# Transformer block with relative-position attention, MLP and a Fourier-domain channel filter

A Trainium2 kernel in Tile, and a series of changes to it. Each change is traced through the code, then its result is given.

The kernel handles 2304 tokens of a 48 by 48 grid with 768 channels, and most of its work is tiled in groups of 384 tokens. Attention is first computed without a row maximum; a flag built from `sums` and `inverse` selects a general softmax under `tc.If(safe < 1)` where that is not safe. The MLP makes three passes over 768 tokens, and `rows_forward` transforms image rows on PE and stores the spectrum to the DRAM tiles `z1`. Fourteen `Unit` objects then go through `columns`, `first`, `second` and `back` as a software pipeline that fills `z2`, and `rows_back` loads `z2`, transforms back, adds `x1` and stores `out`. The scheduler derives waits from tile accesses and slot releases, while `tc.manual_schedule` keeps PE instructions in the order of the code.

## The inputs

The reference program's inputs, by name, type and shape:

~~~text
x: float32 [1, 48, 48, 768]
L0_conv_qkv_w: float32 [768, 2304]
L0_conv_qkv_b: float32 [2304]
L0_conv_proj_w: float32 [768, 768]
L0_conv_proj_b: float32 [768]
L0_conv_rel_pos_h: float32 [95, 64]
L0_conv_rel_pos_w: float32 [95, 64]
L0_conv_ln1_g: float32 [768]
L0_conv_ln1_b: float32 [768]
L0_conv_ln2_g: float32 [768]
L0_conv_ln2_b: float32 [768]
L0_conv_mlp_w1: float32 [768, 3072]
L0_conv_mlp_b1: float32 [3072]
L0_conv_mlp_w2: float32 [3072, 768]
L0_conv_mlp_b2: float32 [768]
L1_conv_w1: float32 [2, 8, 96, 96]
L1_conv_b1: float32 [2, 8, 96]
L1_conv_w2: float32 [2, 8, 96, 96]
L1_conv_b2: float32 [2, 8, 96]
~~~

## The kernel

This version passes the check below. Parts that the changes do not touch are left out, as marked.

~~~python
from contextlib import ExitStack
from functools import partial
import concourse.bass as bass
import concourse.tile as tile
from concourse import mybir
from concourse.bass import ds, ts
from concourse._compat import with_exitstack
F32 = mybir.dt.float32
F32R = mybir.dt.float32r
I32 = mybir.dt.int32
AF = mybir.ActivationFunctionType
ALU = mybir.AluOpType
AX = mybir.AxisListType
PSUM = bass.MemoryType.PSUM
DRAM = bass.MemoryType.DRAM
P = 128
HW = 48
T = HW * HW
NT = T // P
C = 768
NC = C // P
HD = 64
SG = 768
FF = 4 * C
FCH = 256
TB = 768
G = 384
NB = 8
BS = C // NB
CH = C // 2
KW = HW // 2 + 1
LAM = 0.01
LOW = -3.0e38
BIG = 1.0e15
V_LN1G, V_LN1B, V_LN2G, V_LN2B, V_QB, V_KB, V_VB, V_B1 = 0, 6, 12, 18, 24, 30, 36, 42
V_N = V_B1 + FF // P
# ... lines 37 to 62 left out
):
    nc = tc.nc
    def balanced_copy(i, dst, src):
        if i % 2:
            nc.scalar.copy(dst, src)
        else:
            nc.vector.tensor_copy(dst, src)
    const = ctx.enter_context(tc.tile_pool(name="const", bufs=1))
    ident = const.tile([P, P], F32, name="ident")
    nc.sync.dma_start(out=ident, in_=c_ident)
    vec = const.tile([P, V_N], F32, name="vec")
    nc.sync.dma_start(out=vec, in_=vecs)
    eps = const.tile([P, 1], F32, name="eps")
    nc.vector.memset(eps, 1e-5)
    ones = const.tile([P, P], F32, name="ones")
    nc.vector.memset(ones, 1.0)
    def col(i):
        return vec[:, i : i + 1]
    dram = ctx.enter_context(tc.tile_pool(name="scratch", bufs=1, space=DRAM))
    z1 = [dram.tile([HW * 2 * KW, CH], F32, name=f"z1_{k}") for k in range(2)]
    z2 = [dram.tile([HW * 2 * KW, CH], F32, name=f"z2_{k}") for k in range(2)]
    q_d = [dram.tile([P, T], F32, name=f"q_d{i}") for i in range(NC)]
    k_d = [dram.tile([P, T], F32, name=f"k_d{i}") for i in range(NC)]
    v_d = dram.tile([T, C], F32, name="v_d")
    oT = dram.tile([C, T], F32, name="oT")
    big1 = ctx.enter_context(tc.tile_pool(name="big1", bufs=1))
    main = big1.tile([P, NT * C], F32, name="main")
    x1 = main.rearrange("p (t c) -> p t c", t=NT)
    shared = big1.tile([P, NC * TB + 9 * G], F32, name="shared")
    xt = shared[:, : NC * TB].rearrange("p (c t) -> p c t", c=NC)
    xs = shared[:, NC * TB :].rearrange("p (k c t) -> p k c t", k=3, c=3)
    def normalise(pool, src, hat=None, made=None):
        stats = pool.tile([P, 2, 6], F32, name="stats")
        for i in range(2):
            nc.vector.bn_stats(stats[:, i, :], src[:, ts(i, C // 2)])
        mv = pool.tile([P, 2], F32, name="mv")
        nc.vector.bn_aggr(mv, stats.rearrange("p a b -> p (a b)"))
        rstd = pool.tile([P, 1], F32, name="rstd")
        nc.scalar.activation(rstd, mv[:, 1:2], AF.Sqrt, bias=eps)
        nc.vector.reciprocal(rstd, rstd)
        if hat is None:
            hat = pool.tile([P, C], F32, name="hat", bufs=4)
        last = nc.vector.tensor_scalar(hat, src, mv[:, 0:1], rstd, ALU.subtract, ALU.mult)
        if made is not None:
            made.append(last)
        return hat
    def transposed(psum, hats, dst, g, gcol, bcol, tag):
        for c in range(NC):
            tp = psum.tile([P, G], F32, name="tp", tag=tag)
            for i, hat in enumerate(hats):
                nc.tensor.transpose(tp[:, ts(i, P)], hat[:, ts(c, P)], ident)
            if c % 2:
                nc.scalar.activation(
                    dst[:, c, ts(g, G)], tp, AF.Identity, bias=col(bcol + c), scale=col(gcol + c)
                )
            else:
                nc.vector.tensor_scalar(
                    dst[:, c, ts(g, G)], tp, col(gcol + c), col(bcol + c), ALU.mult, ALU.add
                )
    def left(eng, a11, a12, a21, a22, s):
        eng.tensor_tensor(s[0], a21, a22, ALU.add)
        eng.tensor_tensor(s[1], s[0], a11, ALU.subtract)
        eng.tensor_tensor(s[2], a12, s[1], ALU.subtract)
        eng.tensor_tensor(a21, a11, a21, ALU.subtract)
    def right(eng, b11, b12, b21, b22, t):
        eng.tensor_tensor(t[0], b12, b11, ALU.subtract)
        eng.tensor_tensor(t[1], b22, t[0], ALU.subtract)
        eng.tensor_tensor(t[2], b21, t[1], ALU.subtract)
        eng.tensor_tensor(b12, b22, b12, ALU.subtract)
    def sums_of_tokens(xt, xs, piece=None):
        b11, b12, b21, b22 = (xt[:, ds(3 * i, 3), ts(j, G)] for i in range(2) for j in range(2))
        t1, t2, t4 = (xs[:, i] for i in range(3))
        steps = ((t1, b12, b11), (t2, b22, t1), (t4, b21, t2), (b12, b22, b12))
        for i, (dst, a, b) in enumerate(steps):
            if piece is None or piece == min(i, 2):
                nc.vector.tensor_tensor(dst, a, b, ALU.subtract)
    def parts_of_tokens(xt, xs, at=slice(None)):
        blocks = [xt[:, ds(3 * i, 3), ts(j, G)] for i, j in ((0, 0), (1, 0), (0, 1), (1, 1))]
        return [a[:, :, at] for a in (*blocks, *(xs[:, i] for i in range(3)))]
    blocks = x.rearrange("(a h b w) c -> a b h w c", h=8, b=3, w=16)
    def by_rows(a):
        return a.rearrange("p (h b w) -> p b h w", h=8, b=3, w=16)
    def by_blocks(a):
        return a.rearrange("p (b h w) -> p b h w", h=8, b=3, w=16)
    with ExitStack() as flag_scope:
        flag_pool = flag_scope.enter_context(tc.tile_pool(name="flag", bufs=1))
        sums = flag_pool.tile([P, NC * (T // G)], F32, name="sums")
        inverse = flag_pool.tile([P, G], F32, name="inverse")
        nc.vector.memset(inverse, 0.0)
        col_parts = flag_pool.tile([P, 2 * T], F32, name="col_parts")
        col_hi, col_lo = (col_parts[:, ts(i, T)].bitcast(F32R) for i in range(2))
        pw = col_parts.rearrange("p (c f) -> p c f", c=NC)
        with ExitStack() as att:
            cst = att.enter_context(tc.tile_pool(name="att_const", bufs=1))
            relT = cst.tile([P, 2, 2, 112], F32, name="relT")
            select = cst.tile([P, 2, P], F32R, name="select")
            r_pool = att.enter_context(tc.tile_pool(name="att_r", bufs=2))
            b_pool = att.enter_context(tc.tile_pool(name="att_b", bufs=3))
            banks = []
            def small_banks(psum, n):
                banks[:] = [psum.tile([P, G], F32, name=f"small{i}") for i in range(n)]
                for bank in banks:
                    nc.vector.memset(bank, 0.0)
            def small_bank():
                banks.append(banks.pop(0))
                return banks[-1]
            copies = [0]
            def two_parts(hi, lo, src):
                both = shared[:, ds(3 * T + (copies[0] % 2) * G, G)]
                copies[0] += 1
                dims = {f"x{i}": k for i, k in enumerate(src.shape[1:])}
                names = " ".join(dims)
                both = both.rearrange(f"p ({names}) -> p {names}", **dims)
                nc.scalar.copy(both, src)
                nc.scalar.copy(hi, src)
                nc.vector.tensor_tensor(lo, both, hi.bitcast(F32), ALU.subtract)
            heads = {}
            def fetch_values(pr):
                nc.sync.dma_start(
                    out=heads[pr][2], in_=v_d[:, ts(pr, P)].rearrange("(k p) f -> p k f", p=P)
                )
            def fetch(pr, pool=None):
                if pool is None:
                    three = [shared[:, ts(i, T)] for i in range(3)]
                else:
                    three = [pool.tile([P, T], F32, name=name) for name in ("qT", "kT", "v")]
                qT, kT, v = three
                nc.sync.dma_start(out=qT, in_=q_d[pr])
                nc.sync.dma_start(out=kT, in_=k_d[pr])
                heads[pr] = qT, kT, v.rearrange("p (k f) -> p k f", k=NT)
# ... lines 193 to 210 left out
            def relative(pr, c):
# ... lines 212 to 221 left out
                row_hi = r_pool.tile([P, G], F32R, name="row_hi")
                row_lo = r_pool.tile([P, G], F32R, name="row_lo")
                two_parts(row_hi, row_lo, hp)
                terms = b_pool.tile([P, 3, 3, G], F32R, name="terms")
# ... lines 226 to 239 left out
            def constants():
                nc.vector.memset(relT, 0.0)
                for j in range(2):
                    nc.sync.dma_start(out=relT[ts(j, 64), j], in_=rel)
                nc.vector.tensor_scalar(relT, relT, HD**0.5, None, ALU.mult)
                raw = shared[:, ds(3 * T + 2 * G, 2 * P)].rearrange("p (a k) -> p a k", a=2)
                for j in range(2):
                    nc.sync.dma_start(out=raw[ts(j, 64)], in_=c_select)
                nc.vector.tensor_copy(select, raw)
            def queries_keys_values(qkv):
                size = 0
                def view(*shape):
                    nonlocal size
                    n = 1
                    for k in shape:
                        n *= k
                    size += n
                    a = main[:, ds(size - n, n)]
                    if len(shape) == 2:
                        return a.rearrange("p (a b) -> p a b", b=shape[1])
                    return a.rearrange("p (a b c) -> p a b c", b=shape[1], c=shape[2])
                xt, xs = view(NC, TB), view(3, 3, G)
                pairs = [(view(NC, 2, P), view(3, 3, P)) for _ in range(2)]
                wpool = qkv.enter_context(tc.tile_pool(name="qkv_w", bufs=1))
                stage = qkv.enter_context(tc.tile_pool(name="qkv_out", bufs=7))
                upool = qkv.enter_context(tc.tile_pool(name="qkv_u", bufs=2))
                ln1 = qkv.enter_context(tc.tile_pool(name="ln1", bufs=3))
                psum = qkv.enter_context(tc.tile_pool(name="ps_qkv", bufs=1, space=PSUM))
                small_banks(qkv.enter_context(tc.tile_pool(name="ps_q", bufs=1, space=PSUM)), 2)
                wv = wpool.tile([P, NC, C], F32, name="wv")
                wvs = wpool.tile([P, 3, 3, CH], F32, name="wvs")
                def weights_of_values(k):
                    nc.sync.dma_start(
                        out=wv[:, :, ts(k, CH)],
                        in_=qkv_w[:, ds(2 * C + k * CH, CH)].rearrange("(c p) f -> p c f", p=P),
                    )
                    if k == 0:
                        return
                    left(
                        nc.gpsimd, wv[:, 0:3, :CH], wv[:, 3:6, :CH], wv[:, 0:3, CH:], wv[:, 3:6, CH:],
                        [wvs[:, i] for i in range(3)],
                    )
                def weights_of(pr, slot, behind=None):
                    w, ws = pairs[slot]
                    for i in range(2):
# ... lines 285 to 288 left out
                        if behind is not None:
                            tc.add_manual_dep(
# ... lines 291 to 302 left out
                def arrive(g):
                    x3 = b_pool.tile([P, 3, C], F32, name="x3", tag="terms")
                    for i in range(3):
                        nc.sync.dma_start(out=x3[:, i], in_=blocks[g, i])
                    arrived[g] = x3
                normalised = []
                def normal(t):
                    x3 = arrived[t // 3]
                    normalise(ln1, x3[:, t % 3], x3[:, t % 3], normalised)
                def channels_first(g):
                    x3 = arrived[g]
                    for c0 in range(0, NC, 2):
                        tp = [psum.tile([P, G], F32, name=f"m{c0 % 4 + j}") for j in range(2)]
# ... lines 316 to 328 left out
                def seven(product):
                    bank = [psum.tile([P, G], F32, name=f"m{i}") for i in range(4)]
                    def made(i, k, first):
                        product(bank[i], k, first)
                        return bank[i]
                    m1 = upool.tile([P, G], F32, name="m1")
                    nc.scalar.copy(m1, made(0, 1, True))
                    u = upool.tile([P, G], F32, name="u")
                    nc.vector.tensor_tensor(u, made(1, 6, True), m1, ALU.add)
                    u7 = upool.tile([P, G], F32, name="u7")
# ... lines 339 to 343 left out
                def queries_and_keys(p, pr, w, ws):
# ... lines 345 to 350 left out
                    }
                    def product(bank, k, first):
                        a, b = pairs_of[k]
                        for c in range(3):
                            nc.tensor.matmul(
                                bank, a[:, c, :], b[:, c, :], start=(first and c == 0),
                                stop=(c == 2), skip_group_check=not first,
                            )
                    for i, j, bank, other in seven(product):
                        bias = col((V_QB, V_KB)[i - 1] + pr)
                        o = stage.tile([P, G], F32, name="o")
# ... lines 362 to 368 left out
                def values(p, i):
# ... lines 370 to 377 left out
                    }
                    def product(bank, k, first):
                        a, b = pairs_of[k]
                        for c in range(3):
                            nc.tensor.matmul(
                                bank, a[:, c, :], b[:, c, :], start=(first and c == 0),
                                stop=(c == 2), skip_group_check=not first,
                            )
                    for k, j, bank, other in seven(product):
                        o = stage.tile([P, G], F32, name="o")
# ... lines 388 to 437 left out
            with tc.manual_schedule(engines={mybir.EngineType.PE, mybir.EngineType.SP}):
                with ExitStack() as qkv:
                    queries_keys_values(qkv)
                psum = att.enter_context(tc.tile_pool(name="ps_att", bufs=1, space=PSUM))
                small_banks(psum, 1)
                kv_b = att.enter_context(tc.tile_pool(name="att_kv_b", bufs=1))
                o_pool = att.enter_context(tc.tile_pool(name="att_o", bufs=2))
                kv = [None, kv_b]
                exps = main.rearrange("p (n j q) -> p n j q", n=18, j=2)
                RUN = 9
                def scores(pr, c, kt, p):
                    qT, kT = heads[pr][:2]
                    a, b = divmod(kt, 3)
                    sp = psum.tile([P, 2, 512], F32, name="sp", bufs=3)
# ... lines 452 to 464 left out
                def products(op, v, kt0, ps, first):
                    for i in range(first, first + 3):
                        for j in range(2):
                            nc.tensor.matmul(
                                op[ts(j, 64)], v[:, kt0 + i, ts(j, 64)], ps[i][:, j, :],
                                start=(kt0 + i == 0), stop=(kt0 + i == NT - 1),
                            )
                def set_aside(op):
                    ot = o_pool.tile([P, G], F32, name="ot")
                    nc.scalar.copy(ot, op)
                    return ot
                def finish(pr, c, acc, ot):
# ... lines 477 to 482 left out
                    rden = o_pool.tile([P, G], F32, name="rden", bufs=1)
# ... lines 484 to 490 left out
                    o = o_pool.tile([P, G], F32, name="o")
# ... lines 492 to 494 left out
                runs = [(pr, c, u) for pr in range(NC) for c in range(T // G) for u in range(2)]
                waiting = done = op = acc = None
                for n, (pr, c, u) in enumerate(runs):
                    if (c, u) == (1, 0) and pr < NC - 1:
# ... lines 499 to 503 left out
                    if u == 0:
                        acc = o_pool.tile([P, 2, G], F32, name="acc")
# ... lines 506 to 526 left out
                    for i in range(3):
                        if waiting and i:
                            products(*waiting, 3 * (i - 1))
                        if i < len(small):
# ... lines 531 to 535 left out
                    if u == 0:
                        op = psum.tile([P, G], F32, name="op")
                    else:
                        done_acc = acc
                    waiting = (op, heads[pr][2], RUN * u, made)
                for i in (0, 3, 6):
                    products(*waiting, i)
                finish(*runs[-1][:2], acc, set_aside(waiting[0]))
        ln2 = flag_scope.enter_context(tc.tile_pool(name="ln2", bufs=4))
        for i in range(4):
            ln2.tile([P, C], F32, name="hat")
        pj = flag_scope.enter_context(tc.tile_pool(name="proj", bufs=6))
        def residual(t):
            nc.sync.dma_start(out=x1[:, t, :], in_=x[ts(t, P), :])
            nc.gpsimd.tensor_tensor(x1[:, t, :], x1[:, t, :], pb, ALU.add)
        def outputs(t, og=None):
            if og is None:
                og = pj.tile([P, NC, P], F32, name="og")
            nc.sync.dma_start(out=og, in_=oT[:, ts(t, P)].rearrange("(c p) t -> p c t", p=P))
            return og
        def projected(psum, t, og):
            for k in range(2):
                pp = psum.tile([P, CH], F32, name="pp", tag="o")
                for c in range(NC):
                    nc.tensor.matmul(
                        pp, og[:, c, :], pw[:, c, ts(k, CH)], start=(c == 0), stop=(c == NC - 1)
                    )
                half = x1[:, t, ts(k, CH)]
                nc.vector.tensor_tensor(half, pp, half, ALU.add)
        EARLY = NT // 2
        with tc.tile_pool(name="ps_flag", bufs=1, space=PSUM) as psum, tc.tile_pool(
            name="ps_early", bufs=2, space=PSUM
        ) as psum_early, tc.manual_schedule(engines={mybir.EngineType.PE}):
            early = {t: outputs(t) for t in range(3)}
            pb = pj.tile([P, C], F32, name="pb", bufs=1)
            nc.sync.dma_start(out=pb, in_=proj_b[0, :].partition_broadcast(P))
            b2 = pj.tile([P, C], F32, name="b2_early", bufs=1)
# ... lines 573 to 575 left out
            total = flag_pool.tile([P, 2], F32, name="total")
            nc.vector.tensor_reduce(total[:, 0:1], sums, AX.X, ALU.add)
            nc.vector.tensor_reduce(total[:, 1:2], inverse, AX.X, ALU.add)
            within = flag_pool.tile([P, 2], F32, name="within")
            nc.vector.tensor_scalar(within, total, BIG, None, ALU.is_lt)
            both = flag_pool.tile([P, 1], F32, name="both")
            nc.vector.tensor_tensor(both, within[:, 0:1], within[:, 1:2], ALU.mult)
            for t in range(1, EARLY):
                if t == 2:
                    line = psum.tile([1, P], F32, name="line")
                    nc.tensor.transpose(line, both, ident)
                    all_f = flag_pool.tile([1, 1], F32, name="all_f")
                    nc.vector.tensor_reduce(all_f, line, AX.X, ALU.min)
                    all_i = flag_pool.tile([1, 1], I32, name="all_i")
# ... lines 590 to 596 left out
        with tc.If(safe < 1):
            with ExitStack() as att:
                xnT = main.rearrange("p (c t) -> p c t", c=NC)
                with tc.tile_pool(name="g_ln1", bufs=3) as ln1, tc.tile_pool(
                    name="g_ps_ln1", bufs=2, space=PSUM
                ) as psum:
                    for g in range(T // G):
                        hats = []
                        for i in range(3):
                            xi = ln1.tile([P, C], F32, name="g_xt")
# ... lines 607 to 609 left out
                psum = att.enter_context(tc.tile_pool(name="ps_gen", bufs=2, space=PSUM))
                cst = att.enter_context(tc.tile_pool(name="gen_const", bufs=1))
                w_pool = att.enter_context(tc.tile_pool(name="gen_w", bufs=1))
                q_pool = att.enter_context(tc.tile_pool(name="gen_q", bufs=1))
                p_pool = att.enter_context(tc.tile_pool(name="gen_p", bufs=2))
                s_pool = att.enter_context(tc.tile_pool(name="gen_s", bufs=2))
                relT = cst.tile([HD, 2, 112], F32, name="g_relT")
                nc.sync.dma_start(out=relT, in_=rel)
                kb = cst.tile([P, NC], F32, name="g_kb")
# ... lines 619 to 622 left out
                for pr in range(NC):
                    w3 = []
                    for n, name in enumerate(("g_wq", "g_wk", "g_wv")):
                        w = w_pool.tile([P, NC, P], F32, name=name)
# ... lines 627 to 632 left out
                    vb = w_pool.tile([P, P], F32, name="g_vb")
                    nc.sync.dma_start(out=vb, in_=v_b[0, ts(pr, P)].partition_broadcast(P))
                    for g in range(T // G):
                        kp = psum.tile([P, G], F32, name="g_kp", tag="m")
# ... lines 637 to 649 left out
                    for g in range(T // G):
                        vp = psum.tile([P, 3, P], F32, name="g_vp", tag="m")
# ... lines 652 to 660 left out
                    for sg in range(T // SG):
                        q_aug = [
                            q_pool.tile([112, SG], F32, name=f"q_aug{j}", tag=f"q_aug{j}", bufs=2)
                            for j in range(2)
                        ]
                        for i in range(2):
                            qp = psum.tile([P, G], F32, name="qp", tag="m")
# ... lines 668 to 680 left out
                        for i in range(2):
                            hp = psum.tile([P, G], F32, name="g_hp", tag="m")
# ... lines 683 to 693 left out
                        rwT = q_pool.tile([P, SG], F32, name="rwT")
                        q_by_w = [q.rearrange("p (h w) -> p w h", w=HW) for q in q_aug]
                        rwT_by_w = rwT.rearrange("p (h w) -> p w h", w=HW)
                        for i in range(2):
                            wp = psum.tile([P, 24, 16], F32, name="g_wp", tag="m")
# ... lines 699 to 708 left out
                        rw = q_pool.tile([P, SG // P, P], F32, name="rw")
                        for i in range(2):
                            rp = psum.tile([P, 3, P], F32, name="g_rp", tag="m")
# ... lines 712 to 714 left out
                        for j in range(2):
                            for qt in range(SG // P):
                                s = p_pool.tile([P, T], F32, name="s")
                                mx = s_pool.tile([P, T // G], F32, name="mx")
# ... lines 719 to 721 left out
                                for g in range(T // G):
                                    sp = psum.tile([P, G], F32, name="g_sp", tag="s")
# ... lines 724 to 732 left out
                                nmx = s_pool.tile([P, 1], F32, name="nmx")
                                nc.vector.tensor_reduce(nmx, mx, AX.X, ALU.max, negate=True)
                                den = s_pool.tile([P, 1], F32, name="g_den")
                                nc.scalar.activation(s, s, AF.Exp, bias=nmx, accum_out=den)
                                rden = s_pool.tile([P, 1], F32, name="rden")
                                nc.vector.reciprocal(rden, den)
                                diag = s_pool.tile([P, P], F32, name="diag")
                                nc.gpsimd.tensor_scalar(diag, ident, rden, None, ALU.mult)
                                op = psum.tile([P, P], F32, name="g_op", tag="o")
                                for kg in range(NT // 3):
                                    tp = psum.tile([P, 3, P], F32, name="tpp", tag="t")
                                    for i in range(3):
                                        nc.tensor.transpose(tp[:, i, :], s[:, ts(3 * kg + i, P)], ident)
                                    pT = s_pool.tile([P, 3, P], F32, name="pT", bufs=4)
# ... lines 747 to 753 left out
                                bp = psum.tile([P, P], F32, name="bp", tag="m")
                                nc.tensor.matmul(bp, ones, diag, start=True, stop=True)
                                rows = slice(64 * j, 64 * j + 64)
                                bc = s_pool.tile([P, P], F32, name="bc")
                                nc.scalar.copy(bc[rows, :], bp[rows, :])
                                ot = s_pool.tile([P, P], F32, name="ot_g")
                                nc.vector.tensor_tensor(ot[rows, :], op[rows, :], bc[rows, :], ALU.mult)
                                nc.sync.dma_start(
                                    out=oT[ds(pr * P + 64 * j, 64), ds(sg * SG + qt * P, P)],
                                    in_=ot[rows, :],
                                )
            with tc.tile_pool(name="g_ps_proj", bufs=2, space=PSUM) as psum:
# ... lines 766 to 771 left out
        with tc.tile_pool(name="ps_proj", bufs=2, space=PSUM) as psum:
            hats = []
            for t in range(EARLY, NT):
                projected(psum, t, later[t] if t in later else outputs(t))
                n = t - EARLY
                if n < 6:
                    hats.append(normalise(ln2, x1[:, n, :]))
                    nc.gpsimd.tensor_tensor(x1[:, n, :], x1[:, n, :], b2, ALU.add)
                if n in (2, 5):
                    transposed(psum, hats, xt, n // 3, V_LN2G, V_LN2B, tag="t")
# ... lines 782 to 784 left out
    turn = ctx.enter_context(tc.tile_pool(name="turn", bufs=6))
    first_loads = []
    def load_frequencies(half, k0):
        rows = z1[half].rearrange("(r k) c -> r k c", k=KW)
        tiles = []
        for k in range(k0, min(k0 + 4, KW), 2):
            n = min(2, KW - k)
            zi = turn.tile([P, C], F32, name="zi", tag="turn")
            zi = zi[: 2 * HW].rearrange("p (k c) -> p k c", c=CH)
            nc.sync.dma_start(out=zi[:, :n], in_=rows[:, k : k + n, :])
            tiles.append(zi)
        return tiles
    with ExitStack() as mlp:
        bias = mlp.enter_context(tc.tile_pool(name="mlp_const", bufs=1))
        b2 = bias.tile([P, C], F32, name="b2")
        nc.sync.dma_start(out=b2, in_=mlp_b2[0, :].partition_broadcast(P))
        rows_dft = bias.tile([P, 6, 2 * 2 * KW], F32, name="rows_dft")
        nc.sync.dma_start(out=rows_dft, in_=c_rows)
        psum = mlp.enter_context(tc.tile_pool(name="ps_mlp", bufs=1, space=PSUM))
        hpool = mlp.enter_context(tc.tile_pool(name="mlp_h", bufs=2))
        upool = mlp.enter_context(tc.tile_pool(name="mlp_u", bufs=2))
        wpool = mlp.enter_context(tc.tile_pool(name="mlp_w", bufs=2))
        n_f = FF // FCH
        kept = {}
        def hidden(p, n):
            w = wpool.tile([P, NC, FCH], F32, name="w1")
# ... lines 811 to 813 left out
            ws = wpool.tile([P, 3, 3, P], F32, name="w1s")
            a11, a12, a21, a22 = (w[:, ds(3 * j, 3), ts(i, P)] for i in range(2) for j in range(2))
            left(nc.gpsimd, a11, a12, a21, a22, [ws[:, i] for i in range(3)])
            v = wpool.tile([P, 2, C], F32, name="w2")
# ... lines 818 to 820 left out
            vs = wpool.tile([P, 3, CH], F32, name="w2s")
# ... lines 822 to 825 left out
            h = hpool.tile([P, 2, TB], F32, name="hT")
            hs = hpool.tile([P, 3, G], F32, name="hs", bufs=1)
            kept[p, n] = h, hs, v, vs
            bank = [psum.tile([P, G], F32, name=f"h{i}") for i in range(4)]
            def product(i, a, b, start):
                for c in range(3):
                    nc.tensor.matmul(
                        bank[i], a[:, c, :], b[:, c, :],
                        start=(start and c == 0), stop=(c == 2), skip_group_check=not start,
                    )
            def gelu(i, k, src):
                nc.scalar.activation(
                    h[:, i, ts(k, G)], src, AF.Gelu, bias=col(V_B1 + 2 * n + i)
                )
            def summed(src, other, name, bufs=2):
                t = upool.tile([P, G], F32, name=name, bufs=bufs)
                nc.vector.tensor_tensor(t, src, other, ALU.add)
                return t
# ... lines 844 to 846 left out
            m1 = upool.tile([P, G], F32, name="m1")
# ... lines 848 to 868 left out
        def added(p, n, i):
            h, hs, v, vs = kept[p, n]
            bank = [psum.tile([P, CH], F32, name=f"o{k}") for k in range(4)]
            if n == 0:
                acc[i] = upool.tile([P, CH], F32, name=f"acc{i}", bufs=1)
# ... lines 874 to 880 left out
            x11, x12, x21, x22 = (
                x1[:, t + 3 * j, ts(k, CH)] for j in range(2) for k in range(2)
            )
            def product(k, a, b, start, *into):
                nc.tensor.matmul(bank[k], a, b, start=start, stop=True, skip_group_check=not start)
                for dst in into:
                    nc.vector.tensor_tensor(dst, bank[k], dst, ALU.add)
            nc.tensor.matmul(bank[0], a11, b11, start=True, stop=True)
            if n == 0:
                nc.vector.tensor_copy(acc[i], bank[0])
            else:
                nc.vector.tensor_tensor(acc[i], bank[0], acc[i], ALU.add)
            product(1, s2, t2, True, acc[i])
            product(2, s3, t3, True, x22)
            product(3, s1, t1, True, x22)
            product(0, a12, b21, False, x11)
            product(2, a22, t4, False, x21)
            product(3, s4, b22, False, x12)
            if n == n_f - 1:
                nc.vector.tensor_tensor(x21, x21, acc[i], ALU.add)
                nc.gpsimd.tensor_tensor(x12, x12, acc[i], ALU.add)
                nc.gpsimd.tensor_tensor(x22, x22, acc[i], ALU.add)
        def rows_forward(p):
            for k in range(2):
                for g in (2 * p, 2 * p + 1):
                    zt4 = turn.tile([P, 4, CH], F32, name="zt", bufs=2)
                    for a, parts in enumerate(((0,), (1, 2), (3, 4), (5,))):
                        zp = psum.tile([2 * 2 * KW, CH], F32, name="zp", tag=f"o{a}")
                        for b in parts:
                            nc.tensor.matmul(
                                zp, rows_dft[:, b, :], x1[:, 3 * g + b // 2, ts(k, CH)],
                                start=(b == parts[0]), stop=(b == parts[-1]),
                            )
                        zt = zt4[: 2 * 2 * KW, a]
                        if p < 2:
                            nc.scalar.copy(zt, zp)
                        else:
                            balanced_copy(a, zt, zp)
                        nc.sync.dma_start(out=z1[k][ts(4 * g + a, 4 * KW), :], in_=zt)
                if (p, k) == (2, 0):
                    first_loads.extend(load_frequencies(0, k0) for k0 in (0, 4))
        hats = {}
        def normalised(p, i):
            t = 6 * p + i
            hats[i] = turn.tile([P, C], F32, name="hat2", tag="turn")
            normalise(upool, x1[:, t, :], hats[i])
            nc.gpsimd.tensor_tensor(x1[:, t, :], x1[:, t, :], b2, ALU.add)
        def turned(piece):
            for i in range(4 * piece, 4 * piece + 4):
                j, c = divmod(i, NC)
                tp = psum.tile([P, G], F32, name="tp2", tag=f"h{i % 4}")
                for k in range(3):
                    nc.tensor.transpose(tp[:, ts(k, P)], hats[3 * j + k][:, ts(c, P)], ident)
                nc.scalar.activation(
                    xt[:, c, ts(j, G)], tp, AF.Identity, bias=col(V_LN2B + c), scale=col(V_LN2G + c)
                )
        with tc.manual_schedule(engines={mybir.EngineType.PE}):
            for p in range(T // TB):
                for n in range(n_f):
                    work = hidden(p, n)
                    for i in range(3):
                        next(work)
                        if n:
                            added(p, n - 1, i)
                    if p < 2 and 4 <= n < 10:
                        normalised(p + 1, n - 4)
                for i in range(3):
# ... lines 948 to 953 left out
    with ExitStack() as sp:
        psum = sp.enter_context(tc.tile_pool(name="ps_spec", bufs=2, space=PSUM))
        cst = sp.enter_context(tc.tile_pool(name="spec_const", bufs=1))
        zin = sp.enter_context(tc.tile_pool(name="spec_in", bufs=2))
        mid = sp.enter_context(tc.tile_pool(name="spec_mid", bufs=2))
        size = 0
        def view(rows, *shape):
            nonlocal size
            n = 1
            for k in shape:
                n *= k
            size += n
            names = "abc"[: len(shape)]
            dims = dict(zip(names, shape))
            return shared[:rows, ds(size - n, n)].rearrange(
                f"p ({' '.join(names)}) -> p {' '.join(names)}", **dims
            )
# ... lines 971 to 977 left out
        d1 = cst.tile([BS, 2, NB], F32, name="d1")
# ... lines 979 to 991 left out
        NBH = NB // 2
        def by_k(a):
            return a.rearrange("p (k h) -> p k h", h=HW)
        class Unit:
            def __init__(self, half, k0):
                self.half, self.k0 = half, k0
                self.nk = min(4, KW - k0)
                self.n = self.nk * HW
                self.zz = []
            def load(self):
                self.zi = first_loads.pop(0) if first_loads else load_frequencies(self.half, self.k0)
            def columns(self, i):
                if i == 0:
                    self.xf = mid.tile([BS, NBH, 2, 4, HW], F32, name="xf")
                if i >= self.nk:
                    return
                fp = psum.tile([BS, NBH, 2, HW], F32, name="fp", tag="f")
                for b in range(NBH):
                    nc.tensor.matmul(
                        fp[:, b].rearrange("p t h -> p (t h)"), self.zi[i // 2][:, i % 2, ts(b, BS)], cols,
                        start=True, stop=True,
                    )
                balanced_copy(i, self.xf[:, :, :, i, :], fp)
            def first(self, i):
                if i == 0:
                    self.o1 = mid.tile([BS, NBH, 4, 3, HW], F32, name="o1")
# ... lines 1018 to 1021 left out
                lp = psum.tile([BS, 2, 4 * HW], F32, name="lp", tag="l")
# ... lines 1023 to 1035 left out
                nc.gpsimd.tensor_scalar(
                    self.o1[:, i, : self.nk, 0], self.o1[:, i, : self.nk, 2], -1.0, None, ALU.mult
                )
            def second(self, i):
                if i >= self.nk:
                    return
                zz = mid.tile([2 * HW, NBH, BS], F32, name="zz", bufs=10)
                self.zz.append(zz)
                blocks_at = NBH * self.half
                mp = psum.tile([2 * HW, NBH, BS], F32, name="mp2", tag="m")
                for e in range(NBH):
                    for t in range(2):
# ... lines 1048 to 1050 left out
                        )
                nc.vector.tensor_tensor(zz, mp, d2[:, ds(blocks_at, NBH)], ALU.add)
                flat = zz.rearrange("p n o -> p (n o)")
                cl = mid.tile([2 * HW, CH], F32, name="cl", bufs=3)
                nc.vector.tensor_scalar(cl, flat, LAM, -LAM, ALU.min, ALU.max)
                nc.gpsimd.tensor_tensor(flat, flat, cl, ALU.subtract)
            def back(self, i):
# ... lines 1058 to 1060 left out
                if i % 2 == 0:
                    self.y = mid.tile([2 * HW, 2, CH], F32, name="y", bufs=3)
                yp = psum.tile([2 * HW, CH], F32, name="yp", tag="y")
                nc.tensor.matmul(
                    yp, icols, zz.rearrange("p n o -> p (n o)"), start=True, stop=True
                )
                balanced_copy(i, self.y[:, i % 2, :], yp)
                if i % 2 or i == self.nk - 1:
                    n = i % 2 + 1
                    nc.sync.dma_start(
                        out=z2_h[self.half][:, ds(self.k0 + i + 1 - n, n), :], in_=self.y[:, :n]
                    )
        def rows_back(half, g):
            if (T // G * half + g) % 5 in (1, 3):
                zo = turn.tile([P, 4, CH], F32, name="zo2", tag="zt", bufs=2)[: 4 * KW]
            else:
                zo = zin.tile([4 * KW, 4, CH], F32, name="zo", bufs=3)
            (nc.scalar if half else nc.sync).dma_start(
                out=zo, in_=z2[half][ts(g, 16 * KW), :].rearrange("(a p) c -> p a c", a=4)
            )
            yield
            for i in range(3):
                yt = mid.tile([P, CH], F32, name="yt", bufs=4)
                rp = psum.tile([P, CH], F32, name="rps", tag="f")
                for e in range(2):
                    nc.tensor.matmul(
                        rp, irows[:, 2 * i + e, :], zo[:, i + e, :], start=(e == 0), stop=(e == 1)
                    )
                nc.vector.tensor_tensor(yt, rp, x1[:, 3 * g + i, ts(half, CH)], ALU.add)
                nc.sync.dma_start(out=out[ts(3 * g + i, P), ts(half, CH)], in_=yt)
                yield
        units = [Unit(half, k0) for half in range(2) for k0 in range(0, KW, 4)]
        ends = [[rows_back(half, g) for g in range(T // G)] for half in range(2)]
        def in_turn(gens, ahead):
            for gen in gens[:ahead]:
                next(gen)
            yield
            for g, gen in enumerate(gens):
                for _ in range(3):
                    next(gen)
                    yield
                for gen in gens[g + ahead : g + ahead + 1]:
                    next(gen)
        with tc.manual_schedule(engines={mybir.EngineType.PE}):
            first_half, second_half = in_turn(ends[0], 2), in_turn(ends[1], 4)
            for r in range(len(units) + 3):
                if r < len(units):
                    units[r].load()
                for i in range(4):
                    for stage, lag in (("back", 3), ("second", 2), ("first", 1), ("columns", 0)):
                        if 0 <= r - lag < len(units):
                            getattr(units[r - lag], stage)(i)
                    if (r, i) == (len(units) - 2, 3) or (r > len(units) - 2 and i < 3):
                        next(first_half)
            next(second_half)
            for _ in first_half:
                pass
            for _ in second_half:
                pass
def _constants():
    import numpy as np
    n = HW
    k = np.arange(n)
    ang = 2 * np.pi * ((k[:, None] * k[None, :]) % n) / n
    cos, sin = np.cos(ang) / np.sqrt(n), np.sin(ang) / np.sqrt(n)
    onehot = np.repeat(np.eye(n), n, axis=1)
    select = np.zeros((64, 2, 8, 16))
    for part in range(2):
        for upper in range(2):
            for h in range(8):
                select[16 * part + 8 * upper + h, upper, h, :] = 1.0
        for w in range(16):
            select[32 + 16 * part + w, :, :, w] = 1.0
    fr = np.stack([cos[:, :KW], -sin[:, :KW]], 1).reshape(n, 2 * KW)
    twice = np.full((KW, 1), 2.0)
    twice[[0, KW - 1]] = 1.0
    si = sin[:KW] * twice
    si[[0, KW - 1]] = 0.0
    ir = np.concatenate([cos[:KW] * twice, -si], 0)
    fwd = np.zeros((8 * n, 8 * 2 * KW))
    inv = np.zeros((8 * 2 * KW, 8 * n))
    for r in range(8):
        fwd[r * n : (r + 1) * n, r * 2 * KW : (r + 1) * 2 * KW] = fr
        inv[r * 2 * KW : (r + 1) * 2 * KW, r * n : (r + 1) * n] = ir
    rows = np.zeros((P, 6, 4 * KW))
    irows = np.zeros((4 * KW, 6, P))
    for b in range(6):
        t, a = b // 2, (b + 1) // 2
        rows[:, b] = fwd[t * P : (t + 1) * P, a * 4 * KW : (a + 1) * 4 * KW]
        irows[:, b] = inv[a * 4 * KW : (a + 1) * 4 * KW, t * P : (t + 1) * P]
    cols = np.zeros((n, 2, 2, n))
    cols[:, 0, 0], cols[:, 0, 1] = cos, -sin
    cols[:, 1, 0], cols[:, 1, 1] = sin, cos
    icols = np.zeros((2, n, n, 2))
    icols[0, :, :, 0], icols[1, :, :, 0] = cos, -sin
    icols[0, :, :, 1], icols[1, :, :, 1] = sin, cos
    made = {
        "c_ident": np.eye(P),
        "c_onehot": onehot,
        "c_select": select.reshape(64, 2, P),
        "c_rows": rows,
        "c_cols": cols.reshape(2 * n, 2 * n),
        "c_icols": icols.reshape(2 * n, 2 * n),
        "c_irows": irows,
    }
    return {name: np.ascontiguousarray(a, np.float32) for name, a in made.items()}
def _laid_out(x, given):
    import numpy as np
    w = {name: np.asarray(a) for name, a in given.items()}
    def columns(v):
        return v.reshape(-1, P).T
    vecs = np.concatenate(
        [
            columns(v)
# ... lines 1175 to 1205 left out
def kernel(x, **given):
# ... lines 1207 to 1212 left out
    for name, a in {**_laid_out(x, given), **_constants()}.items():
        arrays[f"in_{name}_dram"] = a
        args.append(
            nc.dram_tensor(
# ... lines 1217 to 1219 left out
    args.append(nc.dram_tensor("out_0_dram", (T, C), F32, kind="ExternalOutput").ap())
# ... lines 1221 to 1225 left out
~~~

## The check

Each version is built for the chip and then run in the instruction-level simulator with its race detector on. The run must end, and the outputs must be finite and agree with the reference within bounds. A version can fail by a data race (a PSUM bank conflict among them), a semaphore race, a deadlock, NaN or inf, wrong values, a read of memory that it has not written, or a refusal by the build. The simulator fills memory that was never written with NaN and refuses most reads of bytes that still belong to an earlier tile. Tile gives a tile its slot at its first write; tiles of one tag take their slots in the order in which the code first writes them, while other ready work may be reordered; a deadlock over slots is found when the kernel is built.

## Change 1, to the kernel above

~~~diff
--- before.py
+++ after.py
@@ -1071,11 +1071,8 @@
                         out=z2_h[self.half][:, ds(self.k0 + i + 1 - n, n), :], in_=self.y[:, :n]
                     )
         def rows_back(half, g):
-            if (T // G * half + g) % 5 in (1, 3):
-                zo = turn.tile([P, 4, CH], F32, name="zo2", tag="zt", bufs=2)[: 4 * KW]
-            else:
-                zo = zin.tile([4 * KW, 4, CH], F32, name="zo", bufs=3)
-            (nc.scalar if half else nc.sync).dma_start(
+            zo = zin.tile([4 * KW, 4, CH], F32, name="zo", bufs=3)
+            nc.sync.dma_start(
                 out=zo, in_=z2[half][ts(g, 16 * KW), :].rearrange("(a p) c -> p a c", a=4)
             )
             yield
~~~

The change has `rows_back` load every `z2` group into a `zo` tile of `zin` with `bufs=3`, and issue every load from `nc.sync`. Two things are to be checked: whether the three `zo` slots can serve the order in which `in_turn(ends[0], 2)` and `in_turn(ends[1], 4)` first write and read those tiles, and whether each load on `nc.sync` follows the `back` stores to its `z2` rows.

`T // G` is 6, so the halves have loads f0–f5 and s0–s5. `len(units)` is 14 and `r` ends at 16. The call at `(len(units) - 2, 3)` loads f0 and f1. The twelve calls at r = 13 to 16 compute f0 to f3 and load f2, f3 and f4, stopping before f5. `next(second_half)` then loads s0 to s3, and only `for _ in first_half` loads f5. From f4 on, the `zo` first writes therefore begin f4, s0, s1, s2, s3, f5.

Once f4 is read, s0, s1 and s2 hold all three slots and s3 waits. `tc.manual_schedule` keeps PE in code order, so the matmuls of s0 stand behind those of f5. Those need f5's load, which takes its slot after s3. s3 needs the slot of s0, s1 or s2, so the circle is closed.

The `z2` place holds. Unit 6's `back` is at r = 9 and unit 13's at r = 16, both ahead in code of their half's loads, and read-after-write on `dram.tile` tiles is tracked. The slots alone deadlock the build.

Verdict: it deadlocks.

Result: the version deadlocked.

~~~text
DeadlockException: Deadlock detected!
Tile zo_41804 (needed by I-41805, InstDMACopy from kernel.py::1075) is waiting for a slot of tag 'zo' (without tag= or offset=, a tile's tag is its name) of pool 'spec_in' (bufs=3); all of that tag's slots are held by zo_41798, zo_41800, zo_41802.
If the tiles on a line above must be live at the same time, raise bufs= for their tag or give some of them another tag.
  line 1218, in kernel: with _tile.TileContext(nc) as tc:
~~~

## Change 2, to the kernel above

~~~diff
--- before.py
+++ after.py
@@ -903,7 +903,6 @@
         def rows_forward(p):
             for k in range(2):
                 for g in (2 * p, 2 * p + 1):
-                    zt4 = turn.tile([P, 4, CH], F32, name="zt", bufs=2)
                     for a, parts in enumerate(((0,), (1, 2), (3, 4), (5,))):
                         zp = psum.tile([2 * 2 * KW, CH], F32, name="zp", tag=f"o{a}")
                         for b in parts:
@@ -911,7 +910,7 @@
                                 zp, rows_dft[:, b, :], x1[:, 3 * g + b // 2, ts(k, CH)],
                                 start=(b == parts[0]), stop=(b == parts[-1]),
                             )
-                        zt = zt4[: 2 * 2 * KW, a]
+                        zt = turn.tile([2 * 2 * KW, CH], F32, name="zt", bufs=8)
                         if p < 2:
                             nc.scalar.copy(zt, zp)
                         else:
@@ -1071,11 +1070,8 @@
                         out=z2_h[self.half][:, ds(self.k0 + i + 1 - n, n), :], in_=self.y[:, :n]
                     )
         def rows_back(half, g):
-            if (T // G * half + g) % 5 in (1, 3):
-                zo = turn.tile([P, 4, CH], F32, name="zo2", tag="zt", bufs=2)[: 4 * KW]
-            else:
-                zo = zin.tile([4 * KW, 4, CH], F32, name="zo", bufs=3)
-            (nc.scalar if half else nc.sync).dma_start(
+            zo = zin.tile([4 * KW, 4, CH], F32, name="zo", bufs=3)
+            nc.sync.dma_start(
                 out=zo, in_=z2[half][ts(g, 16 * KW), :].rearrange("(a p) c -> p a c", a=4)
             )
             yield
@@ -1091,18 +1087,11 @@
                 yield
         units = [Unit(half, k0) for half in range(2) for k0 in range(0, KW, 4)]
         ends = [[rows_back(half, g) for g in range(T // G)] for half in range(2)]
-        def in_turn(gens, ahead):
-            for gen in gens[:ahead]:
-                next(gen)
-            yield
-            for g, gen in enumerate(gens):
-                for _ in range(3):
-                    next(gen)
-                    yield
-                for gen in gens[g + ahead : g + ahead + 1]:
-                    next(gen)
+        def pieces(gens):
+            for gen in gens:
+                yield from gen
         with tc.manual_schedule(engines={mybir.EngineType.PE}):
-            first_half, second_half = in_turn(ends[0], 2), in_turn(ends[1], 4)
+            first_half = pieces(ends[0])
             for r in range(len(units) + 3):
                 if r < len(units):
                     units[r].load()
@@ -1110,12 +1099,11 @@
                     for stage, lag in (("back", 3), ("second", 2), ("first", 1), ("columns", 0)):
                         if 0 <= r - lag < len(units):
                             getattr(units[r - lag], stage)(i)
-                    if (r, i) == (len(units) - 2, 3) or (r > len(units) - 2 and i < 3):
-                        next(first_half)
-            next(second_half)
+                    if r > len(units) // 2 + 4:
+                        next(first_half, None)
             for _ in first_half:
                 pass
-            for _ in second_half:
+            for _ in pieces(ends[1]):
                 pass
 def _constants():
     import numpy as np
~~~

The change gives each `zt` its own tile with `bufs=8`, loads every `rows_back` group into `zo` from `nc.sync`, and replaces `in_turn` by `pieces`, started once `r > len(units) // 2 + 4`. Two things are to be checked: whether all `back` stores to `z2[0]` precede the first `rows_back` load, and whether three `zo` slots suffice for the order in which `pieces` writes and reads them.

`range(0, KW, 4)` has seven starts, so `units` holds 14 entries and units 0 to 6 are half 0. `back` has lag 3, so unit 6 stores at r = 9. `r > len(units) // 2 + 4` first holds at r = 12. `pieces(ends[1])` is consumed after the loop, behind unit 13's `back` at r = 16. The `z2` buffers are `dram.tile` tiles, so a load depends on the earlier stores to its bytes and waits for their completion. Every load follows its stores.

`yield from gen` ends one generator before starting the next: one `zo` load, then three pieces whose six matmuls read it. The load of group g + 3 thus stands in code behind all reads of group g, and PE takes the groups in loading order. No reader of a held slot waits for a later load, so three slots suffice.

The tag `zt` now has one user, with `bufs=8`: 8 × 1536 bytes, equal to the former 2 × 6144. Each tile is filled by one copy and read by its own `z1` store.

Verdict: it passes the check.

Result: the version passed the check.

## Change 3, on top of change 2

~~~diff
--- before.py
+++ after.py
@@ -79,7 +79,7 @@
     def col(i):
         return vec[:, i : i + 1]
     dram = ctx.enter_context(tc.tile_pool(name="scratch", bufs=1, space=DRAM))
-    z1 = [dram.tile([HW * 2 * KW, CH], F32, name=f"z1_{k}") for k in range(2)]
+    z1 = [dram.tile([HW * 64, CH], F32, name=f"z1_{k}") for k in range(2)]
     z2 = [dram.tile([HW * 2 * KW, CH], F32, name=f"z2_{k}") for k in range(2)]
     q_d = [dram.tile([P, T], F32, name=f"q_d{i}") for i in range(NC)]
     k_d = [dram.tile([P, T], F32, name=f"k_d{i}") for i in range(NC)]
@@ -785,7 +785,7 @@
     turn = ctx.enter_context(tc.tile_pool(name="turn", bufs=6))
     first_loads = []
     def load_frequencies(half, k0):
-        rows = z1[half].rearrange("(r k) c -> r k c", k=KW)
+        rows = z1[half].rearrange("(r k) c -> r k c", k=32)
         tiles = []
         for k in range(k0, min(k0 + 4, KW), 2):
             n = min(2, KW - k)
@@ -798,7 +798,7 @@
         bias = mlp.enter_context(tc.tile_pool(name="mlp_const", bufs=1))
         b2 = bias.tile([P, C], F32, name="b2")
         nc.sync.dma_start(out=b2, in_=mlp_b2[0, :].partition_broadcast(P))
-        rows_dft = bias.tile([P, 6, 2 * 2 * KW], F32, name="rows_dft")
+        rows_dft = bias.tile([P, 3, 8, 64], F32, name="rows_dft")
         nc.sync.dma_start(out=rows_dft, in_=c_rows)
         psum = mlp.enter_context(tc.tile_pool(name="ps_mlp", bufs=1, space=PSUM))
         hpool = mlp.enter_context(tc.tile_pool(name="mlp_h", bufs=2))
@@ -903,19 +903,25 @@
         def rows_forward(p):
             for k in range(2):
                 for g in (2 * p, 2 * p + 1):
-                    for a, parts in enumerate(((0,), (1, 2), (3, 4), (5,))):
-                        zp = psum.tile([2 * 2 * KW, CH], F32, name="zp", tag=f"o{a}")
-                        for b in parts:
+                    zp = []
+                    for pair in (((0, 0), (0, 1)), ((0, 2), (1, 3)), ((1, 2), (1, 5)),
+                                 ((1, 4), (2, 5)), ((2, 6), (2, 7))):
+                        for i, r in pair:
+                            if r // 2 == len(zp):
+                                zp.append(psum.tile([P, CH], F32, name="zp", tag=f"o{len(zp)}"))
                             nc.tensor.matmul(
-                                zp, rows_dft[:, b, :], x1[:, 3 * g + b // 2, ts(k, CH)],
-                                start=(b == parts[0]), stop=(b == parts[-1]),
+                                zp[r // 2][ts(r % 2, 64)], rows_dft[:, i, r],
+                                x1[:, 3 * g + i, ts(k, CH)],
+                                start=((i, r) not in ((1, 2), (2, 5))),
+                                stop=((i, r) not in ((0, 2), (1, 5))), skip_group_check=True,
                             )
-                        zt = turn.tile([2 * 2 * KW, CH], F32, name="zt", bufs=8)
+                    for a in range(4):
+                        zt = turn.tile([P, CH], F32, name="zt", bufs=8)
                         if p < 2:
-                            nc.scalar.copy(zt, zp)
+                            nc.scalar.copy(zt, zp[a])
                         else:
-                            balanced_copy(a, zt, zp)
-                        nc.sync.dma_start(out=z1[k][ts(4 * g + a, 4 * KW), :], in_=zt)
+                            balanced_copy(a, zt, zp[a])
+                        nc.sync.dma_start(out=z1[k][ts(4 * g + a, P), :], in_=zt)
                 if (p, k) == (2, 0):
                     first_loads.extend(load_frequencies(0, k0) for k0 in (0, 4))
         hats = {}
@@ -1075,14 +1081,24 @@
                 out=zo, in_=z2[half][ts(g, 16 * KW), :].rearrange("(a p) c -> p a c", a=4)
             )
             yield
-            for i in range(3):
+            rp = []
+            for a, pair in enumerate(
+                (((0, 0), (0, 1)), ((1, 0), (0, 1)), ((2, 0), (1, 1)), ((2, 0), (2, 1)))
+            ):
+                if a < 3:
+                    rp.append(psum.tile([P, CH], F32, name="rps", tag="fml"[a]))
+                for i, j in pair:
+                    shared_half = (i, j) in ((0, 1), (2, 0))
+                    nc.tensor.matmul(
+                        rp[i][ts(j, 64)], irows[:, a + i, ts(j, 64)], zo[:, a, :],
+                        start=(not shared_half or a % 2 == 0),
+                        stop=(not shared_half or a % 2 == 1), skip_group_check=shared_half,
+                    )
+                if a == 0:
+                    continue
+                i = a - 1
                 yt = mid.tile([P, CH], F32, name="yt", bufs=4)
-                rp = psum.tile([P, CH], F32, name="rps", tag="f")
-                for e in range(2):
-                    nc.tensor.matmul(
-                        rp, irows[:, 2 * i + e, :], zo[:, i + e, :], start=(e == 0), stop=(e == 1)
-                    )
-                nc.vector.tensor_tensor(yt, rp, x1[:, 3 * g + i, ts(half, CH)], ALU.add)
+                nc.vector.tensor_tensor(yt, rp[i], x1[:, 3 * g + i, ts(half, CH)], ALU.add)
                 nc.sync.dma_start(out=out[ts(3 * g + i, P), ts(half, CH)], in_=yt)
                 yield
         units = [Unit(half, k0) for half in range(2) for k0 in range(0, KW, 4)]
@@ -1119,22 +1135,22 @@
                 select[16 * part + 8 * upper + h, upper, h, :] = 1.0
         for w in range(16):
             select[32 + 16 * part + w, :, :, w] = 1.0
-    fr = np.stack([cos[:, :KW], -sin[:, :KW]], 1).reshape(n, 2 * KW)
+    fr = np.zeros((n, 2, 32))
+    fr[:, 0, :KW], fr[:, 1, :KW] = cos[:, :KW], -sin[:, :KW]
     twice = np.full((KW, 1), 2.0)
     twice[[0, KW - 1]] = 1.0
     si = sin[:KW] * twice
     si[[0, KW - 1]] = 0.0
     ir = np.concatenate([cos[:KW] * twice, -si], 0)
-    fwd = np.zeros((8 * n, 8 * 2 * KW))
+    fwd = np.zeros((8 * n, 8, 64))
     inv = np.zeros((8 * 2 * KW, 8 * n))
     for r in range(8):
-        fwd[r * n : (r + 1) * n, r * 2 * KW : (r + 1) * 2 * KW] = fr
+        fwd[r * n : (r + 1) * n, r] = fr.reshape(n, 64)
         inv[r * 2 * KW : (r + 1) * 2 * KW, r * n : (r + 1) * n] = ir
-    rows = np.zeros((P, 6, 4 * KW))
+    rows = fwd.reshape(3, P, 8, 64).transpose(1, 0, 2, 3)
     irows = np.zeros((4 * KW, 6, P))
     for b in range(6):
         t, a = b // 2, (b + 1) // 2
-        rows[:, b] = fwd[t * P : (t + 1) * P, a * 4 * KW : (a + 1) * 4 * KW]
         irows[:, b] = inv[a * 4 * KW : (a + 1) * 4 * KW, t * P : (t + 1) * P]
     cols = np.zeros((n, 2, 2, n))
     cols[:, 0, 0], cols[:, 0, 1] = cos, -sin
~~~

The change pads each image row of `z1` to 64 rows, and makes `rows_forward` and `rows_back` compute 64-partition halves of their PSUM tiles. Two things are to be checked: whether the `start` flags on `zp` and `rp` open each half once and keep its partial sums, and whether the padded `rows_dft`, `z1` stores and `load_frequencies` agree on where each frequency lies.

The Trainium skill's PSUM page states that a starting matmul clears written bits only on the 32-partition quadrants it writes. Each matmul writes one 64-partition half, quadrants 0–1 or 2–3. In `zp[1]`, (0, 2) starts the lower half, (1, 3) the upper, and (1, 2) adds to the lower. In `zp[2]`, (1, 5) starts the upper, (1, 4) the lower, and (2, 5) adds to the upper. The other four pairs have a half each. In `rp`, half (0, 1) starts at a = 0 and adds at a = 1; (2, 0) starts at a = 2 and adds at a = 3; four halves start once. Each half opens once and keeps its sum. `rp[1]` and `rp[2]` each stay open across one `yield`, in which `second` or `first` takes one tile of the same tag, so the two slots of `m` and `l` serve.

Image row r covers tokens 48r to 48r + 47, so only rows 2 and 5 cross a 128-token tile, and the ten pairs cover all. `fr` puts part j, frequency k at column 32j + k. With R = 8g + r, the stores place it at `z1` row 64R + 32j + k, ending at 3072 = `HW * 64`. `k=32` reads index 2R + j, 96 partitions, with k at most 24. The layouts agree.

Verdict: it passes the check.

Result: the version passed the check.

## Change 4, on top of change 2

~~~diff
--- before.py
+++ after.py
@@ -903,19 +903,27 @@
         def rows_forward(p):
             for k in range(2):
                 for g in (2 * p, 2 * p + 1):
-                    for a, parts in enumerate(((0,), (1, 2), (3, 4), (5,))):
-                        zp = psum.tile([2 * 2 * KW, CH], F32, name="zp", tag=f"o{a}")
-                        for b in parts:
+                    zp = [
+                        psum.tile([2 * 2 * KW, CH], F32, name="zp", tag=f"o{a}") for a in range(4)
+                    ]
+                    for n, pair in enumerate(
+                        (((0, 0), (1, 1)), ((2, 1), (0, 0)), ((4, 2), (5, 3)), ((5, 3), (3, 2)))
+                    ):
+                        for j, (b, a) in enumerate(pair):
+                            at = ts(j, 64)
                             nc.tensor.matmul(
-                                zp, rows_dft[:, b, :], x1[:, 3 * g + b // 2, ts(k, CH)],
-                                start=(b == parts[0]), stop=(b == parts[-1]),
+                                zp[a], rows_dft[at, b, :], x1[at, 3 * g + b // 2, ts(k, CH)],
+                                start=(n % 2 == 0), stop=(n % 2 == 1),
                             )
-                        zt = turn.tile([2 * 2 * KW, CH], F32, name="zt", bufs=8)
-                        if p < 2:
-                            nc.scalar.copy(zt, zp)
-                        else:
-                            balanced_copy(a, zt, zp)
-                        nc.sync.dma_start(out=z1[k][ts(4 * g + a, 4 * KW), :], in_=zt)
+                        if n % 2 == 0:
+                            continue
+                        for a in (n - 1, n):
+                            zt = turn.tile([2 * 2 * KW, CH], F32, name="zt", bufs=8)
+                            if p < 2:
+                                nc.scalar.copy(zt, zp[a])
+                            else:
+                                balanced_copy(a, zt, zp[a])
+                            nc.sync.dma_start(out=z1[k][ts(4 * g + a, 4 * KW), :], in_=zt)
                 if (p, k) == (2, 0):
                     first_loads.extend(load_frequencies(0, k0) for k0 in (0, 4))
         hats = {}
@@ -1075,14 +1083,24 @@
                 out=zo, in_=z2[half][ts(g, 16 * KW), :].rearrange("(a p) c -> p a c", a=4)
             )
             yield
-            for i in range(3):
+            rp = []
+            for a, pair in enumerate(
+                (((0, 0), (0, 1)), ((1, 0), (0, 1)), ((2, 0), (1, 1)), ((2, 0), (2, 1)))
+            ):
+                if a < 3:
+                    rp.append(psum.tile([P, CH], F32, name="rps", tag="fml"[a]))
+                for i, j in pair:
+                    shared_half = (i, j) in ((0, 1), (2, 0))
+                    nc.tensor.matmul(
+                        rp[i][ts(j, 64)], irows[:, a + i, ts(j, 64)], zo[:, a, :],
+                        start=(not shared_half or a % 2 == 0),
+                        stop=(not shared_half or a % 2 == 1), skip_group_check=shared_half,
+                    )
+                if a == 0:
+                    continue
+                i = a - 1
                 yt = mid.tile([P, CH], F32, name="yt", bufs=4)
-                rp = psum.tile([P, CH], F32, name="rps", tag="f")
-                for e in range(2):
-                    nc.tensor.matmul(
-                        rp, irows[:, 2 * i + e, :], zo[:, i + e, :], start=(e == 0), stop=(e == 1)
-                    )
-                nc.vector.tensor_tensor(yt, rp, x1[:, 3 * g + i, ts(half, CH)], ALU.add)
+                nc.vector.tensor_tensor(yt, rp[i], x1[:, 3 * g + i, ts(half, CH)], ALU.add)
                 nc.sync.dma_start(out=out[ts(3 * g + i, P), ts(half, CH)], in_=yt)
                 yield
         units = [Unit(half, k0) for half in range(2) for k0 in range(0, KW, 4)]
~~~

The change splits the `rows_forward` contraction into 64-partition halves that alternate between two `zp` banks, and makes `rows_back` compute 64-partition output halves. Two things are to be checked: whether matmuls from different row halves that write one `zp` bank are kept from overlapping, and whether the half products named in the pairs cover every nonzero part of `rows_dft` and `irows`.

`at = ts(j, 64)` puts the operands of j = 0 on SBUF partitions 0–63 and those of j = 1 on 64–127: two row tiles of the array. The first matmuls are (0, 0) on the lower rows into `zp[0]`, (1, 1) on the upper rows into `zp[1]`, then (2, 1) on the lower rows into `zp[1]`. The last two are consecutive, 384 columns each, on the same partitions of one bank.

The Trainium skill's TensorE page has matmuls of different row groups run concurrently, a few nanoseconds apart, so queue order does not keep (2, 1) out of (1, 1). Its PSUM page says such writes to one bank and quadrant collide. `zp[0]` is likewise written from both row halves, by the first and the fourth matmul.

Coverage holds. Block a spans tokens 96a to 96a + 95. That needs `b` = 0 and 5 in both halves, 1 and 3 in the upper, 2 and 4 in the lower: the eight listed. In `rows_back`, index `a + i` joins block a to tile i, and the pairs reach every touched half. The race in `zp[1]` decides.

Verdict: it fails with a data race.

Result: the version failed with a data race.

~~~text
PsumBankConflict: PSUM bank conflict (core 0): PE WRITE(zp_36815) and the earlier PE WRITE(zp_36815) both use PSUM bank 5, partitions 0-31, and nothing orders them: the earlier instruction is PE instruction #6582 and engine PE is only synchronized with PE instructions through #6578. PSUM collision: two Tensor Engine matmuls from different row tiles (stationary operands at SBUF partitions 64 and 0, tiling mode 64x128) write the same PSUM bank quadrant (partitions 0-99 and 0-99) without ordering. The PE array runs different row tiles of one tiling mode concurrently; on trn2 this is NRT error 1004 (PSUM_COLLISION) at 4 or more fp32 columns per matmul and silently wrong sums at 1-2 columns. Order the two with a semaphore wait, or put them on different banks. (neuron-cc's scheduler fences such pairs, in a pass concourse does not run; Tile serializes the accesses to each PSUM bank.)
[cut]
~~~
